# A change to a kernel

A Trainium2 kernel in raw Bass. Each change is traced through the code before it is run; then its result is given, and at the end why.

## The inputs

The reference program's inputs, by name, type and shape:

~~~text
L0_attn_x: float32 [8, 512, 128]
L0_attn_wq: float32 [128, 128]
L0_attn_wk: float32 [128, 128]
L0_attn_wv: float32 [128, 128]
L0_attn_wo: float32 [128, 128]
L0_attn_w1: float32 [128, 352]
L0_attn_w2: float32 [352, 128]
L0_attn_w3: float32 [128, 352]
L0_attn_ln1_g: float32 [128]
L0_attn_ln1_b: float32 [128]
L0_attn_ln2_g: float32 [128]
L0_attn_ln2_b: float32 [128]
L0_ffn_theta: float32 [128, 128]
L0_ffn_phi: float32 [128, 128]
L0_ffn_theta_noise: float32 [128, 128]
L0_ffn_phi_noise: float32 [128, 128]
~~~

## The kernel

This version passes the check below. Parts that the changes do not touch are left out, as marked.

~~~python
import math
import concourse.bass as bass
import concourse.mybir as mybir
import numpy as np
from contextlib import ExitStack
FP32 = mybir.dt.float32
BF16 = mybir.dt.bfloat16
ALU = mybir.AluOpType
ACT = mybir.ActivationFunctionType
AX = mybir.AxisListType.X
BATCH, SEQ, DIM = 8, 512, 128
HEADS = 16
HD = DIM // HEADS
HIDDEN = 352
P = 128
TILES = SEQ // P
# ... lines 17 to 34 left out
def build(nc, x, cos_t, sin_t, wq, wk, wv, wo, w1, w2, w3, g1, b1, g2, b2,
          theta, phi, theta_n, phi_n, out):
    ctx = ExitStack()
    with ctx:
        def sb(name, shape, dt=FP32):
            return ctx.enter_context(nc.sbuf_tensor(name, shape, dt))
        def sem(name):
            return ctx.enter_context(nc.semaphore(name))
# ... lines 43 to 59 left out
        xt = sb("xt", [P, 2, TILES, P])
        f_st = sb("f_st", [P, 2, TILES, 6])
        f_mv = sb("f_mv", [P, 2, TILES, 2])
        f_negm = sb("f_negm", [P, 2, TILES])
        f_ln = sb("f_ln", [P, 3, TILES])
        f_rs = sb("f_rs", [P, 4, TILES])
        f_vyt = sb("f_vyt", [P, 2, TILES])
        eps_ap = sb("eps_ap", [P, 4])
        n0 = sb("n0", [P, TILES, P])
# ... lines 69 to 76 stand in the diff
        roped = sb("roped", [P, 2, SEQ])
        resid = sb("resid", [P, 2, SEQ])
# ... lines 79 to 95 left out
        hx1 = sb("hx1", [P, TILES, P])
# ... lines 97 to 103 left out
        n3 = sb("n3", [P, TILES, P])
        n3T = sb("n3T", [P, SEQ])
# ... lines 106 to 111 left out
        f_ps = ctx.enter_context(nc.psum_tensor("f_ps", [P, 512], FP32))
        t_ps = ctx.enter_context(nc.psum_tensor("t_ps", [P, 512], FP32))
# ... lines 114 to 121 left out
        x_in = sem("x_in")
        x_stats = sem("x_stats")
        x_mv = sem("x_mv")
        x_negm = sem("x_negm")
# ... lines 126 to 133 stand in the diff
        mag1 = sem("mag1")
        x1_ready = sem("x1_ready")
        x1_stats = sem("x1_stats")
        x1_mv = sem("x1_mv")
        x1_negm = sem("x1_negm")
# ... lines 139 to 141 left out
        vy_ready = sem("vy_ready")
        vy_ln = sem("vy_ln")
# ... lines 144 to 149 stand in the diff
        resid_q = sem("resid_q")
        resid_k = sem("resid_k")
# ... lines 152 to 168 left out
        oT_mm = sem("oT_mm")
        den_done = sem("den_done")
# ... lines 171 to 184 stand in the diff
        silu_u = sem("silu_u")
        x2_stats = sem("x2_stats")
# ... lines 187 to 200 left out
        N_WEIGHTS = 18
        last = BATCH - 1
# ... lines 203 to 216 stand in the diff
                (raw[:, 0, :], theta), (raw[:, 1, :], theta_n), (raw[:, 2, :], phi), (raw[:, 3, :], phi_n),
                (wqk[:, 0, :], wq), (wqk[:, 2, :], wk), (wv_sb[:, :], wv), (cos_sb[:, :], cos_t),
# ... lines 219 to 222 left out
            ):
                sp.dma_start(dst, src).then_inc(weights_in, 16)
            sp.sem_inc(stored, 16)
            def load_x(f, p):
                if not (isinstance(f, int) and f < 2):
                    wait_alone(sp, x1_ready, f - 1)
                sp.dma_start(xt[:, p, :, :], x[f].rearrange("(t p) d -> p t d", p=P)).then_inc(x_in, 16)
            def stack(f, p):
                if not (isinstance(f, int) and f < 1):
                    wait_alone(sp, q_stacked, Q_DMAS * f)
                    wait_alone(sp, k_stacked, K_DMAS * f)
                def spill_q(part, s, n):
                    sp.wait_ge(s, n)
                    sp.dma_start(q_dram[part], parts[:, 0, part, :]).then_inc(q_spilled, 16)
                def spill_k(part, s, n):
                    sp.wait_ge(s, n)
                    sp.dma_start(k_dram[:, part], parts[:, 1, part, :]).then_inc(k_spilled, 16)
                def stack_q(part):
                    wait_alone(sp, q_spilled, 48 * f + 16 * (part + 1))
                    if part == 0 and not (isinstance(f, int) and f < 2):
                        sp.wait_ge(pv_done, 16 * (f - 1))
                    src = q_dram[part].rearrange("(s g d) n -> g d s n", g=2, d=HD)
                    for j in range(len(SLOTS_Q)):
                        for g in range(2) if SLOTS_Q[j] == part else ():
                            sp.dma_start(qz[16 * j + 8 * g:16 * j + 8 * g + 8, p, :, g, :], src[g]).then_inc(q_stacked, 16)
# ... lines 248 to 256 left out
                sp.wait_ge(k_spilled, 48 * (f + 1))
                for row, n in ((0, 3), (48, 2), (80, 1)):
                    sp.dma_start(ks[row:row + 16 * n, p, :, :],
                                 k_dram[:, 0:n].rearrange("s a r n -> (a r) s n")).then_inc(k_stacked, 16)
            def store(w):
# ... lines 262 to 282 stand in the diff
            for n, (t, v) in enumerate(((ident, 0.0), (ident_b, 0.0), (band_mask, 0.0), (causal_mask, 0.0))):
                nc.gpsimd.memset(t[:], v).then_inc(consts_made, 1)
# ... lines 285 to 297 left out
            def norm(dst, src, negm, rs, done):
                for t in range(TILES):
                    ins = nc.gpsimd.tensor_scalar(dst[:, t, :], src[:, t, :], negm[:, t:t + 1], rs[:, t:t + 1],
                                                  ALU.add, ALU.mult)
                ins.then_inc(done, 1)
            def f_n0(f, p):
# ... lines 304 to 315 stand in the diff
            def f_resid_q(f):
                pool.wait_ge(high_ready, 2 * f + 1)
                nc.gpsimd.tensor_tensor(resid[:, 0, :], roped[:, 0, :], parts[:, 0, 0, :], ALU.subtract).then_inc(resid_q, 1)
            def f_low_q(f):
                pool.wait_ge(mid_ready, 2 * f + 1)
                pool.wait_ge(resid_q, f + 1)
                nc.gpsimd.tensor_tensor(parts[:, 0, 2, :], resid[:, 0, :], parts[:, 0, 1, :], ALU.subtract).then_inc(low_q, 1)
# ... lines 323 to 333 left out
            def t_n2(w):
                pool.wait_ge(h_rstd, w + 1)
                wait_alone(pool, h_negm, w + 1)
                norm(n2, h, t_negm[:, 0], t_rs[:, 0], n2_ready)
            def t_u(w, c):
                pool.wait_ge(silu_s, 3 * w + c + 1)
                r = CHUNKS[c][1]
                nc.gpsimd.tensor_tensor(act_up[0:r, c, :], up[0:r, c, :], sg[0:r, 2 + c, :], ALU.mult).then_inc(silu_u, 1)
            def t_n3(w):
# ... lines 343 to 391 stand in the diff
            act.preload_act_table_set("natural_log_exp_and_others")
            def rsqrt(dst, tmp, var, lnsem, done, n):
# ... lines 394 to 399 left out
                nc.scalar.activation(dst, tmp, ACT.Exp, scale=0.5, bias=eps_ap[:, 2:3]).then_inc(done, 1)
            def f_rs0(f):
# ... lines 402 to 413 stand in the diff
            def f_rs1(f):
                act.wait_ge(x1_mv, f + 1)
                rsqrt(f_rs[:, 1, :], f_ln[:, 1, :], f_mv[:, 1, :, 1], x1_lnvar, x1_rstd, f + 1)
            def f_rs2(f):
                act.wait_ge(vy_ready, f + 1)
                rsqrt(f_rs[:, 2, :], f_ln[:, 2, :], f_vyt[:, 1, :], vy_ln, vy_rstd, f + 1)
            def f_high(f, i):
                act.wait_ge(roped_ready, 2 * f + i + 1)
                if not (isinstance(f, int) and f < 1):
                    act.wait_ge(k_spilled if i else q_spilled, 48 * f)
                nc.scalar.activation(parts[:, i, 0, :], roped[:, i, :], ACT.Copy).then_inc(high_ready, 1)
            def f_mid(f, i):
                act.wait_ge(resid_k if i else resid_q, f + 1)
                nc.scalar.activation(parts[:, i, 1, :], resid[:, i, :], ACT.Copy).then_inc(mid_ready, 1)
            def maxT(a, c):
                act.wait_ge(maxT_mm, 4 * a + c + 1)
                if not (isinstance(a, int) and 4 * a + c < 2):
                    act.wait_ge(shift_in, 16 * (4 * a + c - 1))
                nc.scalar.activation(mxT[:, c % 2, :], a_ps[0:16, 1, 0:P], ACT.Copy, scale=-1.0).then_inc(maxT_out, 1)
            def shift(a, p, c):
                act.wait_ge(maxT_out, 4 * a + c + 1)
                dst = qz[SPLIT_ROWS:SHIFT_ROWS, p, 2 * c:2 * c + 2, :, :].rearrange("o s g n -> o (s g n)")
                act.dma_start(dst, mxT[:, c % 2, :]).then_inc(shift_in, 16)
            def exp(b, v):
                kt = (v % 8) // 2
                act.wait_ge(scores, 32 * b + v + 1)
                if not (isinstance(b, int) and 16 * b + v // 2 < 4):
# ... lines 441 to 444 left out
            def o_copy(b, c):
                act.wait_ge(pv_done, 16 * b + 4 * c + 4)
                nc.scalar.activation(o_sb[:, :], o_ps[:, :], ACT.Copy).then_inc(o_out, 1)
            def t_rs0(w):
                act.wait_ge(h_mv, w + 1)
                rsqrt(t_rs[:, 0, :], t_ln[:, 0, :], t_mv[:, 0, :, 1], h_lnvar, h_rstd, w + 1)
            def t_sig(w, c):
                r = CHUNKS[c][1]
                act.wait_ge(tail_dve, 10 * w + 4 + c)
                nc.scalar.activation(sg[0:r, 0, :], up[0:r, c, :], ACT.Exp, scale=-1.0).then_inc(silu_e, 1)
                act.wait_ge(silu_e, 3 * w + c + 1)
                nc.scalar.activation(sg[0:r, 1, :], sg[0:r, 0, :], ACT.Ln, bias=eps_ap[0:r, 3:4]).then_inc(silu_l, 1)
                act.wait_ge(silu_l, 3 * w + c + 1)
                nc.scalar.activation(sg[0:r, 2 + c, :], sg[0:r, 1, :], ACT.Exp, scale=-1.0).then_inc(silu_s, 1)
            def t_rs1(w):
# ... lines 460 to 489 stand in the diff
                    if h == 2 and has_tail:
                        o_copy(w, 3)
                    if h in (10, 18, 26):
                        o_copy(b, h // 8 - 1)
                    if h < 24 and h % 8 == MAXT_AT:
                        maxT(b, h // 8 + 1)
                        shift(b, p, h // 8 + 1)
# ... lines 497 to 502 stand in the diff
                        if h in (13, 15, 17):
# ... lines 504 to 545 stand in the diff
            nc.vector.memset(qz[:], 0.0).then_inc(consts_dve, 1)
            nc.vector.memset(vaug[:], 1.0).then_inc(consts_dve, 1)
# ... lines 548 to 550 left out
            nc.vector.tensor_tensor(ang[:, 0, :], raw[:, 0, :], raw[:, 1, :], ALU.add).then_inc(angles, 1)
            nc.vector.tensor_tensor(ang[:, 1, :], raw[:, 2, :], raw[:, 3, :], ALU.add).then_inc(angles, 1)
            dve.wait_ge(angles, 2)
            nc.vector.tensor_scalar(ang[:, 0, :], ang[:, 0, :], math.pi / 2, None, ALU.add).then_inc(angle_step, 1)
            dve.wait_ge(angle_step, 1)
            big = 1.5 * 2 ** 23
            nc.vector.tensor_scalar(turns[:], ang[:], 1 / (2 * math.pi), big, ALU.mult, ALU.add).then_inc(angle_step, 1)
# ... lines 558 to 560 left out
            nc.vector.scalar_tensor_tensor(out=ang[:], in0=turns[:], scalar=-6.28125, in1=ang[:],
                                           op0=ALU.mult, op1=ALU.add).then_inc(angle_step, 1)
            dve.wait_ge(angle_step, 4)
            nc.vector.scalar_tensor_tensor(out=ang[:], in0=turns[:], scalar=-(2 * math.pi - 6.28125), in1=ang[:],
                                           op0=ALU.mult, op1=ALU.add).then_inc(angle_step, 1)
# ... lines 566 to 573 left out
            def stats(src, st, mv, negm, s_st, s_mv, s_neg, n):
# ... lines 575 to 581 left out
                dve.wait_ge(s_mv, n)
                nc.vector.tensor_scalar(negm, mv[:, :, 0], -1.0, None, ALU.mult).then_inc(s_neg, 1)
# ... lines 584 to 597 stand in the diff
                dve.wait_ge(vy_part, f + 1)
                nc.vector.tensor_tensor(f_vyt[:, 1, :], f_vyt[:, 0, :], f_rs[:, 1, :], ALU.mult).then_inc(vy_ready, 1)
            def f_rs2(f):
# ... lines 601 to 613 stand in the diff
                                      f_ps[:, :].rearrange("p (a d) -> p a d", d=HD)).then_inc(front_dve, 1)
            def f_resid_k(f):
                dve.wait_ge(high_ready, 2 * f + 2)
                nc.vector.tensor_tensor(resid[:, 1, :], roped[:, 1, :], parts[:, 1, 0, :], ALU.subtract).then_inc(resid_k, 1)
            def f_low_k(f):
                dve.wait_ge(mid_ready, 2 * f + 2)
                nc.vector.tensor_tensor(parts[:, 1, 2, :], resid[:, 1, :], parts[:, 1, 1, :], ALU.subtract).then_inc(low_k, 1)
            def amax(a, c, j):
# ... lines 622 to 630 left out
            def o_norm(b, c):
                dve.wait_ge(oT_mm, 4 * b + c + 1)
                oT = o_ps[:, :].rearrange("p (t h n) -> p t h n", t=TILES, h=4)
# ... lines 634 to 704 stand in the diff
                    if h == 3 and has_tail:
# ... lines 706 to 711 stand in the diff
                        if h == 6:
                            t_h(w, 1 - p)
                        if h == 11:
                            t_n2T(w)
                        if h in (12, 13, 14):
                            t_up(w, h - 12)
                        if h in (15, 17, 19):
# ... lines 719 to 759 stand in the diff
            mm = nc.tensor.matmul
            pe.wait_ge(masks_made, 5)
# ... lines 762 to 765 left out
            def transposes(dst, src, done):
                for t in range(TILES):
                    ins = nc.tensor.transpose(dst[:, t * P:(t + 1) * P], src[:, t, :], ident[:, :])
                ins.then_inc(done, 1)
            def spectral(dst, srcT, half, done):
                for i in range(2):
                    t = 2 * half + i
                    ins = mm(dst[:, i * 2 * P:(i + 1) * 2 * P], srcT[:, t * P:(t + 1) * P], spec_w[:, :],
                             start=True, stop=True)
                ins.then_inc(done, 1)
            def f_T0(f):
# ... lines 777 to 789 stand in the diff
                mm(f_ps[:, :], wqk[:, i, :], n1T[:, :], start=True, stop=True).then_inc(front_mm, 1)
            def f_v(f):
                pe.wait_ge(front_dve, 6 * f + 5)
                for t in range(TILES):
                    ins = mm(f_ps[:, t * P:(t + 1) * P], n1T[:, t * P:(t + 1) * P], wv_sb[:, :], start=True, stop=True)
                ins.then_inc(front_mm, 1)
            def amax(a, p, c, j):
# ... lines 797 to 800 left out
                first_ever = isinstance(a, int) and a == 0 and c == 0
# ... lines 802 to 820 left out
            def maxT(a, c):
                pe.wait_ge(max_done, A_USES * (4 * a + c + 1))
                nc.tensor.transpose(a_ps[0:16, 1, 0:P], mx[:, c % 2, :, :, :].rearrange("p s g t -> p (s g t)"),
                                    ident[:, :]).then_inc(maxT_mm, 1)
            def score(b, p, v):
# ... lines 826 to 828 left out
                if not (isinstance(b, int) and 32 * b + v < 3):
# ... lines 830 to 833 left out
            def pv(b, p, s):
                c, kt = divmod(s, 4)
                pe.wait_ge(masked, 16 * b + s + 1)
                if kt == 0 and not (isinstance(b, int) and 4 * b + c < 1):
# ... lines 838 to 844 left out
            def oT(b, c):
                pe.wait_ge(o_out, 4 * b + c + 1)
                for t in range(TILES):
                    ins = nc.tensor.transpose(o_ps[:, t * P:(t + 1) * P], o_sb[:, t * P:(t + 1) * P], ident[:, :])
# ... lines 849 to 855 stand in the diff
                for t in range(TILES):
                    ins = mm(t_ps[:, t * P:(t + 1) * P], attnT[:, t * P:(t + 1) * P], wo_sb[:, :], start=True, stop=True)
# ... lines 858 to 864 stand in the diff
                pe.wait_ge(tail_dve, 10 * w + 3 + i)
                mm(t_ps[0:r, :], (w3_sb if i >= 3 else w1_sb)[:, at:at + r], n2T[:, :], start=True, stop=True).then_inc(tail_mm, 1)
            def t_w2(w, half):
                if half == 0:
                    pe.wait_ge(tail_dve, 10 * w + 9)
                for t in (2 * half, 2 * half + 1):
                    for c, (_, r) in enumerate(CHUNKS):
                        ins = mm(t_ps[:, t * P:(t + 1) * P], gated[0:r, c, t * P:(t + 1) * P], w2_sb[0:r, c, :],
                                 start=(c == 0), stop=(c == 2))
                if half == 1:
# ... lines 875 to 897 stand in the diff
                    uses = MAX_AT[k] if c < 3 else MAX_AT_NEXT[k] if has_front else ()
                    a = (b, p, c + 1) if c < 3 else (f, 1 - p, 0)
                    score(b, p, h)
                    if h == 1 and has_tail:
                        pv(w, 1 - p, 15)
                    if k == MAXT_AT and c < 3 or k == MAXT_AT_NEXT and c == 3 and has_front:
                        maxT(a[0], a[2])
                    for j in uses[0:1]:
                        amax(*a, j)
                    if h == 3 and has_tail:
# ... lines 908 to 910 left out
                    if has_tail:
                        if h == 11:
                            t_n2(w)
                        if h in (12, 13, 14):
                            t_ffn(w, h - 12)
                        if h in (15, 17, 19):
# ... lines 917 to 926 stand in the diff
                        if h == 4:
                            t_attn(w)
# ... lines 929 to 955 stand in the diff
                t_w2(w, 0)
                t_w2(w, 1)
                t_n3(w)
                t_spec(w, 0)
                t_spec(w, 1)
            batches(pe, first, body, tail)
# ... lines 962 to 969 left out
def kernel(**inputs):
# ... lines 971 to 983 left out
    out = nc.dram_tensor("out", (BATCH, SEQ, DIM), FP32, kind="ExternalOutput").ap()
# ... lines 985 to 989 left out
~~~

## The check

Each version is built for the chip and then run in the instruction-level simulator with its race detector on. The run must end, and the outputs must be finite and agree with the reference within bounds. A version can fail by a data race, a semaphore race, a deadlock, NaN or inf, wrong values, a read of memory that it has not written, or a refusal by the build. The simulator fills memory that was never written with NaN and refuses most reads of bytes that still belong to an earlier tile.

## Change 1, to the kernel above

~~~diff
--- before.py
+++ after.py
@@ -69,8 +69,9 @@
         n0T = sb("n0T", [P, SEQ])
         f_sq = sb("f_sq", [P, TILES, 2 * P])
         f_z = sb("f_z", [P, TILES, P])
-        x1 = sb("x1", [P, 2, TILES, P])
+        x1 = sb("x1", [P, TILES, P])
         y = sb("y", [P, 2, TILES, P])
+        xy = sb("xy", [P, 2, TILES, P])
         yn = sb("yn", [P, TILES, P])
         n1T = sb("n1T", [P, SEQ])
         rot = sb("rot", [P, 2, 2, SEQ])
@@ -126,8 +127,9 @@
         x_lnvar = sem("x_lnvar")
         x_rstd = sem("x_rstd")
         n0_ready = sem("n0_ready")
+        early_mm = sem("early_mm")
+        early_act = sem("early_act")
         front_mm = sem("front_mm")
-        front_act = sem("front_act")
         front_dve = sem("front_dve")
         z1_ready = sem("z1_ready")
         lnz1 = sem("lnz1")
@@ -144,6 +146,7 @@
         vy_rstd = sem("vy_rstd")
         rs2_ready = sem("rs2_ready")
         y_ready = sem("y_ready")
+        xy_ready = sem("xy_ready")
         yn_ready = sem("yn_ready")
         roped_ready = sem("roped_ready")
         high_ready = sem("high_ready")
@@ -171,14 +174,14 @@
         attn_done = sem("attn_done")
         tail_mm = sem("tail_mm")
         tail_dve = sem("tail_dve")
-        tail_act = sem("tail_act")
+        late_mm = sem("late_mm")
+        late_act = sem("late_act")
         h_stats = sem("h_stats")
         h_mv = sem("h_mv")
         h_negm = sem("h_negm")
         h_lnvar = sem("h_lnvar")
         h_rstd = sem("h_rstd")
         n2_ready = sem("n2_ready")
-        hx1_ready = sem("hx1_ready")
         silu_e = sem("silu_e")
         silu_l = sem("silu_l")
         silu_s = sem("silu_s")
@@ -203,14 +206,18 @@
         def wait_alone(eng, s, n):
             eng.wait_ge(s, n)
             eng.sem_inc(waits_passed, 1)
-        def batches(eng, front, body, tail):
-            front(0, 0)
-            body(0, 0, True, False)
-            with eng.Fori(0, (BATCH - 2) // 2) as pair:
-                body(2 * pair + 1, 1, True, True)
-                body(2 * pair + 2, 0, True, True)
-            body(last, last % 2, False, True)
-            tail(last, last % 2)
+        def batches(eng, first, body, tail):
+            def peeled(b):
+                body(b, b % 2, b + 2 <= last, b + 1 <= last, b >= 1, b >= 2)
+            first()
+            peeled(0)
+            peeled(1)
+            with eng.Fori(1, BATCH // 2 - 1) as pair:
+                body(2 * pair, 0, True, True, True, True)
+                body(2 * pair + 1, 1, True, True, True, True)
+            peeled(last - 1)
+            peeled(last)
+            tail()
         @block.sync
         def _(sp):
             for dst, src in (
@@ -262,21 +269,20 @@
                 wait_alone(sp, x3_ready, w + 1)
                 sp.dma_start(out[w].rearrange("(t p) d -> p t d", p=P), x3[:, :, :]).then_inc(stored, 16)
             def step(f, p):
-                stack(f, p)
                 if not (isinstance(f, int) and f == last):
                     load_x(f + 1, 1 - p)
-                if not (isinstance(f, int) and f < 2):
-                    store(f - 2)
+                stack(f, p)
+                if not (isinstance(f, int) and f < 3):
+                    store(f - 3)
             load_x(0, 0)
-            step(0, 0)
-            step(1, 1)
+            for f in range(3):
+                step(f, f % 2)
             with sp.Fori(1, BATCH // 2 - 1) as pair:
-                step(2 * pair, 0)
                 step(2 * pair + 1, 1)
-            step(BATCH - 2, 0)
+                step(2 * pair + 2, 0)
             step(last, 1)
-            store(BATCH - 2)
-            store(last)
+            for w in range(BATCH - 3, BATCH):
+                store(w)
             sp.wait_ge(stored, 16 * BATCH + 16)
         @block.gpsimd
         def _(pool):
@@ -304,12 +310,14 @@
                 pool.wait_ge(x_rstd, f + 1)
                 wait_alone(pool, x_negm, f + 1)
                 norm(n0, xt[:, p], f_negm[:, 0], f_rs[:, 0], n0_ready)
-            def f_yn(f, p):
+            def f_yn(f):
                 pool.wait_ge(rs2_ready, f + 1)
                 wait_alone(pool, x1_negm, f + 1)
-                norm(yn, x1[:, p], f_negm[:, 1], f_rs[:, 3], yn_ready)
+                norm(yn, x1, f_negm[:, 1], f_rs[:, 3], yn_ready)
             def f_y(f, p):
-                norm(y[:, p], x1[:, p], f_negm[:, 1], f_rs[:, 1], y_ready)
+                norm(y[:, p], x1, f_negm[:, 1], f_rs[:, 1], y_ready)
+                pool.wait_ge(y_ready, f + 1)
+                nc.gpsimd.tensor_tensor(xy[:, p, :, :], x1[:, :, :], y[:, p, :, :], ALU.add).then_inc(xy_ready, 1)
             def f_rope(f, i):
                 pool.wait_ge(front_dve, 6 * f + 3 + 2 * i)
                 nc.gpsimd.tensor_tensor(roped[:, i, :], rot[:, i, 0, :], rot[:, i, 1, :], ALU.add).then_inc(roped_ready, 1)
@@ -343,49 +351,52 @@
                 pool.wait_ge(x2_rstd, w + 1)
                 wait_alone(pool, x2_negm, w + 1)
                 norm(n3, x2, t_negm[:, 1], t_rs[:, 1], n3_ready)
-            def first(f, p):
-                f_n0(f, p)
-                f_yn(f, p)
-                f_y(f, p)
-                f_rope(f, 0)
-                f_resid_q(f)
-                f_low_q(f)
-                f_rope(f, 1)
-            def body(b, p, has_front, has_tail):
+            def first():
+                f_n0(0, 0)
+                f_yn(0)
+                f_y(0, 0)
+                f_rope(0, 0)
+                f_resid_q(0)
+                f_rope(0, 1)
+                f_low_q(0)
+                f_n0(1, 1)
+            def body(b, p, has_early, has_front, has_tail, has_late):
                 f, w = b + 1, b - 1
                 for h in range(UNITS):
                     if h % 2 == 1:
                         mask(b, h // 2)
+                    if has_early:
+                        if h == 14:
+                            f_n0(b + 2, p)
                     if has_front:
-                        if h == 1:
-                            f_n0(f, 1 - p)
-                        if h == 11:
-                            f_yn(f, 1 - p)
-                        if h == 12:
-                            f_y(f, 1 - p)
-                        if h == 15:
+                        if h == 3:
+                            f_yn(f)
+                        if h == 8:
                             f_rope(f, 0)
-                        if h == 17:
+                        if h == 10:
                             f_resid_q(f)
                             f_rope(f, 1)
-                        if h == 19:
+                        if h == 12:
                             f_low_q(f)
+                        if h == 20:
+                            f_y(f, 1 - p)
+                    if has_late:
+                        if h == 1:
+                            t_n3(b - 2)
                     if has_tail:
                         if h == 9:
                             t_n2(w)
                         if h in (14, 16, 18):
                             t_u(w, (h - 14) // 2)
-                        if h == 25:
-                            t_n3(w)
-            def tail(w, p):
-                t_n2(w)
+            def tail():
+                t_n3(last - 1)
+                t_n2(last)
                 for c in range(3):
-                    t_u(w, c)
-                t_n3(w)
+                    t_u(last, c)
+                t_n3(last)
             batches(pool, first, body, tail)
         @block.scalar
         def _(act):
-            act.sem_inc(tail_act, 3)
             act.wait_ge(angles, 6)
             nc.scalar.activation(spec_w[:, 0:P], ang[:, 0, :], ACT.Sin).then_inc(spec_ready, 1)
             nc.scalar.activation(spec_w[:, P:2 * P], ang[:, 1, :], ACT.Sin).then_inc(spec_ready, 1)
@@ -402,12 +413,12 @@
                 act.wait_ge(x_mv, f + 1)
                 rsqrt(f_rs[:, 0, :], f_ln[:, 0, :], f_mv[:, 0, :, 1], x_lnvar, x_rstd, f + 1)
             def f_n0T(f):
-                act.wait_ge(front_mm, 9 * f + 1)
-                nc.scalar.activation(n0T[:, :], f_ps[:, :], ACT.Copy).then_inc(front_act, 1)
+                act.wait_ge(early_mm, 3 * f + 1)
+                nc.scalar.activation(n0T[:, :], f_ps[:, :], ACT.Copy).then_inc(early_act, 1)
             def f_square(f, half):
-                act.wait_ge(front_mm, 9 * f + 2 + half)
+                act.wait_ge(early_mm, 3 * f + 2 + half)
                 nc.scalar.activation(f_sq[:, 2 * half:2 * half + 2, :].rearrange("p t n -> p (t n)"), f_ps[:, :],
-                                     ACT.Square).then_inc(front_act, 1)
+                                     ACT.Square).then_inc(early_act, 1)
             def f_mag1(f):
                 act.wait_ge(z1_ready, f + 1)
                 magnitude(f_z[:, :, :], f_z[:, :, :], f_z[:, :, :], lnz1, mag1, f + 1)
@@ -460,30 +471,32 @@
                 act.wait_ge(x2_mv, w + 1)
                 rsqrt(t_rs[:, 1, :], t_ln[:, 1, :], t_mv[:, 1, :, 1], x2_lnvar, x2_rstd, w + 1)
             def t_n3T(w):
-                act.wait_ge(tail_mm, 13 * w + 11)
-                nc.scalar.activation(n3T[:, :], t_ps[:, :], ACT.Copy).then_inc(tail_act, 1)
+                act.wait_ge(late_mm, 3 * w + 1)
+                nc.scalar.activation(n3T[:, :], t_ps[:, :], ACT.Copy).then_inc(late_act, 1)
             def t_square(w, half):
-                act.wait_ge(tail_mm, 13 * w + 12 + half)
+                act.wait_ge(late_mm, 3 * w + 2 + half)
                 nc.scalar.activation(t_sq[:, 2 * half:2 * half + 2, :].rearrange("p t n -> p (t n)"), t_ps[:, :],
-                                     ACT.Square).then_inc(tail_act, 1)
+                                     ACT.Square).then_inc(late_act, 1)
             def t_mag2(w):
                 act.wait_ge(z2_ready, w + 1)
                 magnitude(t_z[:, :, :], t_z[:, :, :], t_z[:, :, :], lnz2, mag2, w + 1)
-            def first(f, p):
-                f_rs0(f)
-                f_n0T(f)
-                f_square(f, 0)
-                f_square(f, 1)
-                f_mag1(f)
-                f_rs1(f)
-                f_rs2(f)
-                f_high(f, 0)
-                f_mid(f, 0)
-                f_high(f, 1)
-                f_mid(f, 1)
-                maxT(f, 0)
-                shift(f, p, 0)
-            def body(b, p, has_front, has_tail):
+            def first():
+                for f in range(2):
+                    f_rs0(f)
+                    f_n0T(f)
+                    f_square(f, 0)
+                    f_square(f, 1)
+                    f_mag1(f)
+                    if f == 0:
+                        f_rs1(0)
+                        f_rs2(0)
+                        f_high(0, 0)
+                        f_mid(0, 0)
+                        f_high(0, 1)
+                        f_mid(0, 1)
+                maxT(0, 0)
+                shift(0, 0, 0)
+            def body(b, p, has_early, has_front, has_tail, has_late):
                 f, w = b + 1, b - 1
                 for h in range(UNITS):
                     exp(b, h)
@@ -497,6 +510,13 @@
                     if h == 24 + MAXT_AT_NEXT and has_front:
                         maxT(f, 0)
                         shift(f, 1 - p, 0)
+                    if has_late:
+                        if h == 7:
+                            t_n3T(b - 2)
+                        if h in (8, 9):
+                            t_square(b - 2, h - 8)
+                        if h == 11:
+                            t_mag2(b - 2)
                     if has_tail:
                         if h == 8:
                             t_rs0(w)
@@ -504,42 +524,41 @@
                             t_sig(w, (h - 13) // 2)
                         if h == 24:
                             t_rs1(w)
-                        if h == 26:
-                            t_n3T(w)
-                        if h in (27, 28):
-                            t_square(w, h - 27)
-                        if h == 30:
-                            t_mag2(w)
                     if has_front:
-                        if h == 0:
-                            f_rs0(f)
-                        if h == 3:
-                            f_n0T(f)
-                        if h in (4, 5):
-                            f_square(f, h - 4)
-                        if h == 7:
-                            f_mag1(f)
+                        if h == 1:
+                            f_rs1(f)
+                        if h == 2:
+                            f_rs2(f)
                         if h == 9:
-                            f_rs1(f)
-                        if h == 10:
-                            f_rs2(f)
-                        if h == 16:
                             f_high(f, 0)
-                        if h == 18:
+                        if h == 11:
                             f_high(f, 1)
                             f_mid(f, 0)
-                        if h == 20:
+                        if h == 13:
                             f_mid(f, 1)
-            def tail(w, p):
-                o_copy(w, 3)
-                t_rs0(w)
+                    if has_early:
+                        if h == 13:
+                            f_rs0(b + 2)
+                        if h == 18:
+                            f_n0T(b + 2)
+                        if h in (19, 20):
+                            f_square(b + 2, h - 19)
+                        if h == 22:
+                            f_mag1(b + 2)
+            def tail():
+                o_copy(last, 3)
+                t_n3T(last - 1)
+                t_square(last - 1, 0)
+                t_square(last - 1, 1)
+                t_rs0(last)
+                t_mag2(last - 1)
                 for c in range(3):
-                    t_sig(w, c)
-                t_rs1(w)
-                t_n3T(w)
-                t_square(w, 0)
-                t_square(w, 1)
-                t_mag2(w)
+                    t_sig(last, c)
+                t_rs1(last)
+                t_n3T(last)
+                t_square(last, 0)
+                t_square(last, 1)
+                t_mag2(last)
             batches(act, first, body, tail)
         @block.vector
         def _(dve):
@@ -584,14 +603,14 @@
             def f_stats0(f, p):
                 dve.wait_ge(x_in, 16 * (f + 1))
                 stats(xt[:, p], f_st[:, 0], f_mv[:, 0], f_negm[:, 0, :], x_stats, x_mv, x_negm, f + 1)
+            def f_z1(f):
+                dve.wait_ge(early_act, 3 * f + 3)
+                nc.vector.tensor_tensor(f_z[:, :, :], f_sq[:, :, 0:P], f_sq[:, :, P:2 * P], ALU.add).then_inc(z1_ready, 1)
             def f_x1(f, p):
-                dve.wait_ge(front_act, 3 * f + 3)
-                nc.vector.tensor_tensor(f_z[:, :, :], f_sq[:, :, 0:P], f_sq[:, :, P:2 * P], ALU.add).then_inc(z1_ready, 1)
-            def f_x1b(f, p):
                 dve.wait_ge(mag1, f + 1)
-                nc.vector.tensor_tensor(x1[:, p, :, :], xt[:, p, :, :], f_z[:, :, :], ALU.add).then_inc(x1_ready, 1)
+                nc.vector.tensor_tensor(x1[:, :, :], xt[:, p, :, :], f_z[:, :, :], ALU.add).then_inc(x1_ready, 1)
                 dve.wait_ge(x1_ready, f + 1)
-                stats(x1[:, p], f_st[:, 1], f_mv[:, 1], f_negm[:, 1, :], x1_stats, x1_mv, x1_negm, f + 1)
+                stats(x1, f_st[:, 1], f_mv[:, 1], f_negm[:, 1, :], x1_stats, x1_mv, x1_negm, f + 1)
             def f_vy(f):
                 dve.wait_ge(x1_rstd, f + 1)
                 nc.vector.tensor_tensor(f_vyt[:, 0, :], f_mv[:, 1, :, 1], f_rs[:, 1, :], ALU.mult).then_inc(vy_part, 1)
@@ -601,13 +620,13 @@
                 dve.wait_ge(vy_rstd, f + 1)
                 nc.vector.tensor_tensor(f_rs[:, 3, :], f_rs[:, 1, :], f_rs[:, 2, :], ALU.mult).then_inc(rs2_ready, 1)
             def f_n1T(f):
-                dve.wait_ge(front_mm, 9 * f + 4)
+                dve.wait_ge(front_mm, 6 * f + 1)
                 nc.vector.tensor_scalar(n1T[:, :], f_ps[:, :], gb[:, 0:1], gb[:, 1:2], ALU.mult, ALU.add).then_inc(front_dve, 1)
             def f_rot(f, i, j):
-                dve.wait_ge(front_mm, 9 * f + 5 + 2 * i + j)
+                dve.wait_ge(front_mm, 6 * f + 2 + 2 * i + j)
                 nc.vector.tensor_tensor(rot[:, i, j, :], f_ps[:, :], (sin_sb if j else cos_sb)[:, :], ALU.mult).then_inc(front_dve, 1)
             def f_v(f, p):
-                dve.wait_ge(front_mm, 9 * f + 9)
+                dve.wait_ge(front_mm, 6 * f + 6)
                 if not (isinstance(f, int) and f < 2):
                     dve.wait_ge(pv_done, 16 * (f - 1))
                 nc.vector.tensor_copy(vaug[:, p, :, :, 0:HD].rearrange("p t h d -> p (t h) d"),
@@ -634,71 +653,69 @@
                 nc.vector.reciprocal(rden[:, :, :], oT[:, :, :, HD]).then_inc(den_done, 1)
                 dve.wait_ge(den_done, 4 * b + c + 1)
                 if c == 0 and not (isinstance(b, int) and b < 1):
-                    dve.wait_ge(tail_mm, 13 * (b - 1) + 1)
+                    dve.wait_ge(tail_mm, 10 * (b - 1) + 1)
                 for t in range(TILES):
                     dst = attn[:, t, 32 * c:32 * c + 32].rearrange("p (h d) -> p h d", h=4)
                     ins = nc.vector.tensor_tensor(dst, oT[:, t, :, 0:HD],
                                                   rden[:, t, :].unsqueeze(2).to_broadcast([P, 4, HD]), ALU.mult)
                 ins.then_inc(attn_done, 1)
             def t_attnT(w):
-                dve.wait_ge(tail_mm, 13 * w + 1)
+                dve.wait_ge(tail_mm, 10 * w + 1)
                 nc.vector.tensor_copy(attnT[:, :], t_ps[:, :]).then_inc(tail_dve, 1)
             def t_h(w, p):
-                wait_alone(dve, y_ready, w + 1)
-                dve.wait_ge(tail_mm, 13 * w + 2)
+                wait_alone(dve, xy_ready, w + 1)
+                dve.wait_ge(tail_mm, 10 * w + 2)
                 nc.vector.tensor_tensor(h[:, :, :], t_ps[:, :].rearrange("p (t n) -> p t n", t=TILES),
-                                        y[:, p, :, :], ALU.add).then_inc(tail_dve, 1)
+                                        y[:, p, :, :], ALU.add)
+                nc.vector.tensor_tensor(hx1[:, :, :], t_ps[:, :].rearrange("p (t n) -> p t n", t=TILES),
+                                        xy[:, p, :, :], ALU.add).then_inc(tail_dve, 1)
                 dve.wait_ge(tail_dve, 10 * w + 2)
-                nc.vector.tensor_tensor(hx1[:, :, :], h[:, :, :], x1[:, p, :, :], ALU.add).then_inc(hx1_ready, 1)
                 stats(h, t_st[:, 0], t_mv[:, 0], t_negm[:, 0, :], h_stats, h_mv, h_negm, w + 1)
             def t_n2T(w):
-                dve.wait_ge(tail_mm, 13 * w + 3)
+                dve.wait_ge(tail_mm, 10 * w + 3)
                 nc.vector.tensor_scalar(n2T[:, :], t_ps[:, :], gb[:, 2:3], gb[:, 3:4], ALU.mult, ALU.add).then_inc(tail_dve, 1)
             def t_up(w, c):
                 r = CHUNKS[c][1]
-                dve.wait_ge(tail_mm, 13 * w + 4 + c)
+                dve.wait_ge(tail_mm, 10 * w + 4 + c)
                 nc.vector.tensor_scalar(up[0:r, c, :], t_ps[0:r, :], -43.0, None, ALU.max).then_inc(tail_dve, 1)
             def t_gate(w, c):
                 r = CHUNKS[c][1]
-                dve.wait_ge(tail_mm, 13 * w + 7 + c)
+                dve.wait_ge(tail_mm, 10 * w + 7 + c)
                 dve.wait_ge(silu_u, 3 * w + c + 1)
                 nc.vector.tensor_tensor(gated[0:r, c, :], t_ps[0:r, :], act_up[0:r, c, :], ALU.mult).then_inc(tail_dve, 1)
             def t_x2(w):
-                dve.wait_ge(tail_mm, 13 * w + 10)
-                dve.wait_ge(hx1_ready, w + 1)
+                dve.wait_ge(tail_mm, 10 * w + 10)
                 nc.vector.tensor_tensor(x2[:, :, :], t_ps[:, :].rearrange("p (t n) -> p t n", t=TILES),
                                         hx1[:, :, :], ALU.add).then_inc(tail_dve, 1)
                 dve.wait_ge(tail_dve, 10 * w + 10)
                 stats(x2, t_st[:, 1], t_mv[:, 1], t_negm[:, 1, :], x2_stats, x2_mv, x2_negm, w + 1)
             def t_z2(w):
-                dve.wait_ge(tail_act, 3 * w + 6)
+                dve.wait_ge(late_act, 3 * w + 3)
                 nc.vector.tensor_tensor(t_z[:, :, :], t_sq[:, :, 0:P], t_sq[:, :, P:2 * P], ALU.add).then_inc(z2_ready, 1)
             def t_x3(w):
                 dve.wait_ge(mag2, w + 1)
                 dve.wait_ge(stored, 16 * w + 16)
                 nc.vector.tensor_tensor(x3[:, :, :], x2[:, :, :], t_z[:, :, :], ALU.add).then_inc(x3_ready, 1)
-            def first(f, p):
-                f_stats0(f, p)
-                f_x1(f, p)
-                f_x1b(f, p)
-                f_vy(f)
-                f_rs2(f)
-                f_n1T(f)
-                f_rot(f, 0, 0)
-                f_rot(f, 0, 1)
-                f_rot(f, 1, 0)
-                f_rot(f, 1, 1)
-                f_v(f, p)
-                f_resid_k(f)
-                f_low_k(f)
+            def first():
+                f_stats0(0, 0)
+                f_z1(0)
+                f_x1(0, 0)
+                f_vy(0)
+                f_rs2(0)
+                f_n1T(0)
+                for i in range(4):
+                    f_rot(0, i // 2, i % 2)
+                f_v(0, 0)
+                f_resid_k(0)
+                f_low_k(0)
+                f_stats0(1, 1)
+                f_z1(1)
                 for j in range(A_USES):
-                    amax(f, 0, j)
-            def body(b, p, has_front, has_tail):
+                    amax(0, 0, j)
+            def body(b, p, has_early, has_front, has_tail, has_late):
                 f, w = b + 1, b - 1
                 for h in range(UNITS):
                     c, k = divmod(h, 8)
-                    if h == 0 and has_front:
-                        f_stats0(f, 1 - p)
                     if c < 3 or has_front:
                         for j in (MAX_AT if c < 3 else MAX_AT_NEXT)[k]:
                             amax(*((b, c + 1) if c < 3 else (f, 0)), j)
@@ -706,6 +723,11 @@
                         o_norm(w, 3)
                     if h in (11, 19, 27):
                         o_norm(b, h // 8 - 1)
+                    if has_late:
+                        if h == 10:
+                            t_z2(b - 2)
+                        if h == 12:
+                            t_x3(b - 2)
                     if has_tail:
                         if h == 4:
                             t_attnT(w)
@@ -719,41 +741,42 @@
                             t_gate(w, (h - 15) // 2)
                         if h == 22:
                             t_x2(w)
-                        if h == 29:
-                            t_z2(w)
-                        if h == 31:
-                            t_x3(w)
                     if has_front:
-                        if h == 6:
+                        if h == 0:
                             f_x1(f, 1 - p)
-                        if h == 8:
-                            f_x1b(f, 1 - p)
-                        if h == 9:
+                        if h == 1:
                             f_vy(f)
+                        if h == 2:
+                            f_rs2(f)
+                        if h == 5:
+                            f_n1T(f)
+                        if h in (6, 7, 8, 9):
+                            f_rot(f, (h - 6) // 2, h % 2)
                         if h == 10:
-                            f_rs2(f)
+                            f_v(f, 1 - p)
                         if h == 12:
-                            f_n1T(f)
-                        if h in (13, 14, 15, 16):
-                            f_rot(f, (h - 13) // 2, (h - 13) % 2)
-                        if h == 17:
-                            f_v(f, 1 - p)
-                        if h == 19:
                             f_resid_k(f)
+                        if h == 14:
+                            f_low_k(f)
+                    if has_early:
+                        if h == 12:
+                            f_stats0(b + 2, p)
                         if h == 21:
-                            f_low_k(f)
-            def tail(w, p):
-                o_norm(w, 3)
-                t_attnT(w)
-                t_h(w, p)
-                t_n2T(w)
+                            f_z1(b + 2)
+            def tail():
+                o_norm(last, 3)
+                t_attnT(last)
+                t_h(last, last % 2)
+                t_z2(last - 1)
+                t_n2T(last)
+                t_x3(last - 1)
                 for c in range(3):
-                    t_up(w, c)
+                    t_up(last, c)
                 for c in range(3):
-                    t_gate(w, c)
-                t_x2(w)
-                t_z2(w)
-                t_x3(w)
+                    t_gate(last, c)
+                t_x2(last)
+                t_z2(last)
+                t_x3(last)
             batches(dve, first, body, tail)
         @block.tensor
         def _(pe):
@@ -777,13 +800,13 @@
                 pe.wait_ge(n0_ready, f + 1)
                 if not (isinstance(f, int) and f < 1):
                     pe.wait_ge(front_dve, 6 * f)
-                transposes(f_ps, n0, front_mm)
+                transposes(f_ps, n0, early_mm)
             def f_spec(f, half):
-                pe.wait_ge(front_act, 3 * f + 1 + half)
-                spectral(f_ps, n0T, half, front_mm)
+                pe.wait_ge(early_act, 3 * f + 1 + half)
+                spectral(f_ps, n0T, half, early_mm)
             def f_T1(f):
                 pe.wait_ge(yn_ready, f + 1)
-                pe.wait_ge(front_act, 3 * f + 3)
+                pe.wait_ge(early_act, 3 * f + 3)
                 transposes(f_ps, yn, front_mm)
             def f_proj(f, i):
                 pe.wait_ge(front_dve, 6 * f + 1 + i)
@@ -849,7 +872,8 @@
                 ins.then_inc(oT_mm, 1)
             def t_attn(w):
                 pe.wait_ge(attn_done, 4 * w + 4)
-                pe.wait_ge(tail_act, 3 * w + 3)
+                if not (isinstance(w, int) and w < 1):
+                    pe.wait_ge(tail_dve, 10 * w)
                 transposes(t_ps, attn, tail_mm)
             def t_wo(w):
                 pe.wait_ge(tail_dve, 10 * w + 1)
@@ -858,7 +882,10 @@
                 ins.then_inc(tail_mm, 1)
             def t_n2(w):
                 pe.wait_ge(n2_ready, w + 1)
-                pe.wait_ge(tail_dve, 10 * w + 2)
+                if isinstance(w, int) and w < 1:
+                    pe.wait_ge(tail_dve, 2)
+                else:
+                    pe.wait_ge(late_act, 3 * w)
                 transposes(t_ps, n2, tail_mm)
             def t_ffn(w, i):
                 at, r = CHUNKS[i % 3]
@@ -875,23 +902,28 @@
                     ins.then_inc(tail_mm, 1)
             def t_n3(w):
                 pe.wait_ge(n3_ready, w + 1)
-                pe.wait_ge(tail_dve, 10 * w + 10)
-                transposes(t_ps, n3, tail_mm)
+                if isinstance(w, int) and w == last:
+                    pe.wait_ge(tail_dve, 10 * w + 10)
+                else:
+                    pe.wait_ge(tail_dve, 10 * w + 12)
+                transposes(t_ps, n3, late_mm)
             def t_spec(w, half):
-                pe.wait_ge(tail_act, 3 * w + 4 + half)
-                spectral(t_ps, n3T, half, tail_mm)
-            def first(f, p):
-                f_T0(f)
-                f_spec(f, 0)
-                f_spec(f, 1)
-                f_T1(f)
-                for i in range(4):
-                    f_proj(f, i)
-                f_v(f)
+                pe.wait_ge(late_act, 3 * w + 1 + half)
+                spectral(t_ps, n3T, half, late_mm)
+            def first():
+                for f in range(2):
+                    f_T0(f)
+                    f_spec(f, 0)
+                    f_spec(f, 1)
+                    if f == 0:
+                        f_T1(0)
+                        for i in range(4):
+                            f_proj(0, i)
+                        f_v(0)
                 for j in range(A_USES):
-                    amax(f, p, 0, j)
-                maxT(f, 0)
-            def body(b, p, has_front, has_tail):
+                    amax(0, 0, 0, j)
+                maxT(0, 0)
+            def body(b, p, has_early, has_front, has_tail, has_late):
                 f, w = b + 1, b - 1
                 for h in range(UNITS):
                     c, k = divmod(h, 8)
@@ -917,10 +949,11 @@
                             t_ffn(w, 3 + (h - 15) // 2)
                         if h in (20, 21):
                             t_w2(w, h - 20)
-                        if h == 26:
-                            t_n3(w)
-                        if h in (27, 28):
-                            t_spec(w, h - 27)
+                    if has_late:
+                        if h == 7:
+                            t_n3(b - 2)
+                        if h in (8, 9):
+                            t_spec(b - 2, h - 8)
                     for j in uses[1:]:
                         amax(*a, j)
                     if has_tail:
@@ -929,27 +962,32 @@
                         if h == 5:
                             t_wo(w)
                     if has_front:
-                        if h == 3:
-                            f_T0(f)
-                        if h in (4, 5):
-                            f_spec(f, h - 4)
-                        if h == 12:
+                        if h == 5:
                             f_T1(f)
-                        if h in (13, 14, 15, 16):
-                            f_proj(f, h - 13)
-                        if h == 17:
+                        if h in (6, 7, 8, 9):
+                            f_proj(f, h - 6)
+                        if h == 10:
                             f_v(f)
+                    if has_early:
+                        if h == 18:
+                            f_T0(b + 2)
+                        if h in (19, 20):
+                            f_spec(b + 2, h - 19)
                     if h % 2 == 1 and h >= 5:
                         s = (h - 3) // 2
                         if s % 4 == 1:
                             pv(b, p, s - 1)
                         if s % 4 != 0:
                             pv(b, p, s)
-            def tail(w, p):
+            def tail():
+                w, p = last, last % 2
                 pv(w, p, 15)
                 oT(w, 3)
                 t_attn(w)
                 t_wo(w)
+                t_n3(w - 1)
+                t_spec(w - 1, 0)
+                t_spec(w - 1, 1)
                 t_n2(w)
                 for i in range(6):
                     t_ffn(w, i)
~~~

### Trace

**Step 1, hunks in order.**
- Buffers: `x1` loses its parity axis. `xy` [P,2,TILES,P] is new, a net growth of 2048 bytes per partition.
- Semaphores: `front_act`, `tail_act` and `hx1_ready` go. `early_mm`, `early_act`, `xy_ready`, `late_mm` and `late_act` come.
- `batches`: batches 0, 1, 6, 7 are peeled, with a loop over pairs 1 and 2 (batches 2 to 5).
- SP: `load_x(f + 1)` moves in front of `stack(f, p)`. Stores lag by three.
- Pool: `f_y` also makes `xy`. `f_n0` runs for b+2, `t_n3` for b-2.
- ACT: the early (b+2) and late (b-2) stages move. The initial `sem_inc(tail_act, 3)` goes.
- DVE: `f_x1` splits into `f_z1` and `f_x1`. `t_h` writes both `h` and `hx1`. Counts become 6 and 10 per batch.
- PE: transposes and spectral products move to the early and late semaphores. The waits guarding `t_ps` and `f_ps` change.

**Step 2, counters.** Per batch, `early_mm` gets T0 plus two spectral halves = 3. `front_mm` gets T1, four projections and v = 6. `tail_mm` gets attn, wo, n2, six ffn and w2 = 10. `late_mm` gets 3. The waits `6 * f + 2 + 2 * i + j`, `6 * f + 6`, `10 * w + 10` and `3 * w + 2 + half` match. `early_act` and `late_act` get one copy and two squares = 3. `tail_dve` stays at 10: attnT, h, n2T, three up, three gated, x2.

**Step 3, does `t_ps` get overwritten early?** In body b, PE runs attn(w), wo(w), n3(w-1), two spectral halves, n2(w). `t_n3(w-1)` waits for `10 * (w-1) + 12` = 10w+2, which is `t_h(w)`'s second read of `t_ps`. `t_n2(w)` waits `late_act` ≥ 3w, both squares of w-1. `t_attn(w)` waits for 10w, so `x2(w-1)` has read the bank. For w=0 the literal 2 stands in. In the tail, `t_n3(7)` waits for 80, reached by `x2(7)`. The bank is ordered throughout.

**Step 4, `f_ps`.** `f_T0(b+2)` waits `front_dve` ≥ 6(b+2), the v read of b+1. `f_T1(f)` waits `early_act` ≥ 3f+3. In `first`, T0(1) follows v(0) and waits for 6. Nothing overlaps here.

**Step 5, single `x1`.** Can `f_x1(b+1)`, at DVE h=0 of body b, overwrite `x1` while Pool's `f_y(b)` from h=20 of body b-1 reads it? Earlier, at h=27, DVE passed `o_norm(b-1, 2)`, which needs `oT_mm`, hence `pv_done` through chunk 2, hence `masked` for mask 11. Pool issues that at h=23, after all instructions of `f_y`, and each Q7 core takes its instructions in order. For batch 0, `f_resid_k(0)` needs `high_ready` 2, hence `roped_ready` 2, which Pool issues after `f_y(0, 0)`. The overwrite is closed, and the same chain covers `f_rs[:, 1]` and `f_negm[:, 1]`.

**Step 6, `y` and `xy`.** `f_y` waits `y_ready` ≥ f+1 before the add, and `t_h` waits `xy_ready` ≥ w+1, so both buffers are written before use. The overwrite by `f_y(b+1)` at h=20 follows Pool's `t_u(w, c)`, whose `silu_s` depends on `tail_dve` 10w+4 and above, after `t_h(w)`. All Pool operands are SBUF. In `t_h` each instruction has one PSUM input. `hx1` is written and read on DVE, with the wait for 10w+2 between.

**Step 7, other reuse.** `n0`: Pool's `f_n0(b+2)` needs `x_rstd`, which ACT makes after `f_n0T(b+1)`. `f_sq`: ACT passes `mag1`, hence `z1_ready`, before the next squares. `x2`: `t_x3(b-2)` at h=12 precedes `t_x2(b-1)` at h=22. `n3` is guarded through `t_rs1`, which follows `n3T` in ACT order. No overlap appears.

**Step 8, progress.** DVE h=0 x1, ACT h=1 and 2, DVE h=2, Pool h=3 yn, PE h=5 T1, DVE h=5 to 10: each need points to an earlier unit or an already issued item. SP steps are 0,1,2, then 3 to 6, then 7; stores 0 to 4 inside, 5 to 7 at the end. The last load is `load_x(7)`. No cycle shows.

**Step 9, `x_in` in steady state.** With load first, can loads f and f+1 be in flight together? `load_x(f + 1)` follows `stack(f - 1)`, which needs `k_spilled` for f-1. The low part of k comes from `f_low_k(f-1)`, which DVE runs at h=14 of body f-2, after `f_stats0(f)` at h=12 waited `x_in` ≥ 16(f+1). The final k spill's own wait line is left out, but its data is that part. So in the steady state load f has landed first.

**Step 10, `x_in` at the start.** SP runs `load_x(0, 0)`; the guard `f < 2` skips the wait. Then `step(0, 0)` now begins with `load_x(f + 1, 1 - p)`, that is `load_x(1, 1)`, whose guard also skips the wait. Nothing stands between the two. Before the change `stack(0, 0)` stood between them, and its spills depend on batch 0's data having arrived.
Now both transfers add to `x_in`, 16 each, with no order. DVE's first wait is `dve.wait_ge(x_in, 16 * (f + 1))` with f=0, that is 16. The Trainium skill's DMA page says a DMA's sixteen increments come from engines finishing independently, that completion is not FIFO per issuing engine, and that two DMAs in flight on one semaphore can meet a wait before the first has landed. Eight increments from load 0 and eight from load 1 make 16, so `f_stats0(0, 0)` may read `xt[:, 0]` too soon. Nothing else gates that read among the printed lines.

**Step 11, the next load.** `load_x(2)` in `step(1, 1)` waits `x1_ready` ≥ 1 and follows `stack(0)`. In `first`, `f_stats0(1, 1)` stands after `f_low_k(0)`, so the data of `stack(0)` do not need load 1.

**Step 12, weighing.** PSUM, buffer reuse, counts and progress all close. What stands is the wait for 16 on `x_in`, reachable by two unordered DMAs, present in program text on every schedule. The detector should report it as a semaphore race at batch 0. The doubt is whether it treats two loads of one queue as ordered. The forecast is a semaphore race.

Verdict before the run: it fails with a semaphore race (chance of passing: 25 in 100).

### Result

The version failed with a semaphore race.

~~~text
SemaphoreRace: DVE (I-2720) waits for semaphore $108 x_in >= 16, which can be met by SP (I-71) (incremented it to 16) and also by SP (I-72) (incremented it to 32): on hardware the wait may pass after either.
~~~

## Trying a fix

Step 10 found this. DVE (I-2720) is `f_stats0(0, 0)` waiting for 16; SP (I-71) and SP (I-72) are loads 0 and 1. Each load needs its predecessor's full `x_in` count before issue. A wait inside `load_x` covers 0/1, 1/2 and every later pair.

~~~diff
--- before.py
+++ after.py
@@ -234,4 +234,6 @@
                 if not (isinstance(f, int) and f < 2):
                     wait_alone(sp, x1_ready, f - 1)
+                if not (isinstance(f, int) and f < 1):
+                    wait_alone(sp, x_in, 16 * f)
                 sp.dma_start(xt[:, p, :, :], x[f].rearrange("(t p) d -> p t d", p=P)).then_inc(x_in, 16)
             def stack(f, p):
~~~

Load f now starts only after `x_in` has reached 16f, so its increments are ordered after those that the DVE wait for 16f counted. The load still stands before `stack(f, p)`. The new wait needs only a load already issued, so it closes no cycle, and no buffer grows. The remaining risks are a fault that the first message hid and the extra increments of `waits_passed`. A pass is likely. Chance of passing: 83 in 100.

The patched version passed the check.

The run confirms that the wait in `load_x` removes the race on `x_in`, and no second fault shows; the patched version was not run on a chip. It cures the fault. Waiting for the predecessor's full count before issue is enough, but a load does not need exactly that: a load ordered after the DVE wait for its predecessor would be safe too. The patch gives up the overlap of loads 0 and 1. One semaphore for each parity of `xt` would be another place to mend, and could keep loads 0 and 1 in flight together; it was not tried.

## Why change 1 failed

The message says that the wait may pass after either increment, and the Trainium skill's DMA page gives the reason: SDMA engines finish independently, so two DMAs in flight on one semaphore can satisfy a wait before the first has landed. In the original kernel `stack(f, p)` stood in front of `load_x(f + 1, 1 - p)`, and its spills hold data computed after `f_stats0` has passed its wait. On hardware the read could be stale.

The trace in hindsight. The forecast of a semaphore race was right, and by the real cause. Step 10 decided it. One point of step 1 is false, without effect on the argument: `f_x1` does not split; the old `f_x1` and `f_x1b` are renamed `f_z1` and `f_x1`.

Step 12's doubt, whether loads on one queue count as ordered, is settled by the message for this wait: the increments of loads 0 and 1 on `x_in` do not.

Step 9 rests partly on the left-out wait of the final k spill, as it says. Step 5 relies on the body of `mask`, which is left out. The passing run agrees with both but shows nothing about a chip.

To carry over. When a change moves a DMA earlier on its queue, check whether what it moved past was the only thing keeping two DMAs from being in flight on one semaphore while a wait counts only the first of them, with the first trips traced separately from the steady state because their guards skip waits.
